# A change to a kernel

A Trainium2 kernel in raw Bass. Each change is traced through the code before it is run; then its result is given, and at the end why.

## The inputs

From the reference program:

~~~python
kernel_name = 'mk_flamingo_gated_d2_seqx_r4_36c070'
~~~

The reference program's inputs, by name, type and shape:

~~~text
x: float32 [8, 256, 512]
ctx_2048: float32 [8, 256, 512]
g_xattn: float32 [2]
g_ffn: float32 [2]
L0_ffn_w_gate_up: float32 [4096, 512]
L0_ffn_w_proj: float32 [512, 2048]
L1_xattn_q_w: float32 [512, 512]
L1_xattn_q_b: float32 [512]
L1_xattn_k_w: float32 [512, 512]
L1_xattn_k_b: float32 [512]
L1_xattn_v_w: float32 [512, 512]
L1_xattn_v_b: float32 [512]
L1_xattn_k_img_w: float32 [512, 512]
L1_xattn_k_img_b: float32 [512]
L1_xattn_v_img_w: float32 [512, 512]
L1_xattn_v_img_b: float32 [512]
L1_xattn_o_w: float32 [512, 512]
L1_xattn_o_b: float32 [512]
L1_xattn_norm_q_w: float32 [512]
L1_xattn_norm_k_w: float32 [512]
L1_xattn_norm_k_img_w: float32 [512]
L1_ffn_w_norm: float32 [512]
L1_ffn_w_gv: float32 [4096, 512]
L1_ffn_w_out: float32 [512, 2048]
~~~

## The kernel

This version passes the check below. Parts that the changes do not touch are left out, as marked.

~~~python
from collections import namedtuple
from contextlib import ExitStack
import concourse.bass as bass
from concourse import mybir
ALU = mybir.AluOpType
ACT = mybir.ActivationFunctionType
F32 = mybir.dt.float32
BF16 = mybir.dt.bfloat16
F16 = mybir.dt.float16
AX_X = mybir.AxisListType.X
P = 128
D = 512
KD = D // P
HID = 2048
KH = HID // P
NB = 8
S = 256
TB = S // P
NT = NB * TB
NH = 16
DH = D // NH
# ... lines 22 to 27 stand in the diff
W_STEP = W_COLS // NB
W_HALF = W_STEP // 2
LN_EPS = 1e-5
# ... lines 31 to 39 stand in the diff
    c_hik c_hiq c_lok c_loq c_stkk c_stkq c_stkkr c_stkqr c_sc c_scr c_mhl c_mt c_mtr c_st c_ex c_pv c_pvr c_po c_por c_xo
    d_ve d_rstd d_xn d_msx d_invx d_h d_tq d_q d_sv d_qt d_qtr d_g d_gu d_sg d_u d_so d_tu d_u16 d_ut d_utr d_y d_res
    d_tx d_xr
""".split())
class Own:
    def __init__(self, sem):
        self.sem, self.n = sem, 0
    def up(self):
        self.n += 1
        return self.sem, 1
    def now(self):
        return self.sem, self.n
class Ring:
    def __init__(self, banks, order):
        self.banks, self.order = banks, order
        assert len(order) % len(banks) == 0
        self.index = {o[0]: k for k, o in enumerate(order) if o}
    def bank(self, name):
        return self.banks[self.index[name] % len(self.banks)]
    def freed(self, name, turn):
        k = self.index[name]
        while True:
            k -= len(self.banks)
            if k < 0:
                k += len(self.order)
                turn -= 1
            if self.order[k]:
                _, sem, n, j, late = self.order[k]
                if turn < 0 or turn - late in range(NB):
                    return sem, n * max(0, turn - late) + j + 1 if turn >= 0 else 0
def views(arena, plan):
    out, at = {}, 0
# ... lines 72 to 87 left out
def part_of(split, t, high, inner):
    v = split[:, t, :].rearrange("p (h a c) -> p a h c", a=4, c=DH)
    at = 0 if high else (1 if inner else 2)
    return v[:, at:at + 3:2] if inner else v[:, at:at + 2]
def twice(src, t):
    v = src[:, t, :].rearrange("p (h c) -> p h c", c=DH)
    return bass.AP(tensor=v.tensor, offset=v.offset, ap=[v.ap[0], (0, 2), v.ap[1], v.ap[2]])
# ... lines 95 to 106 stand in the diff
        X = sb("X", [P, NT * D], F32)
        W0 = sb("W0", [P, W_COLS], BF16)
        W1 = sb("W1", [P, W_COLS], BF16)
        ARENA = sb("ARENA", [P, 16336], F32)
# ... lines 111 to 115 left out
        keep, kept = views(ARENA, KEEP)
        rest = ARENA[:, (kept + 31) // 32 * 8:]
        def area(a, plan):
            v, used = views(a, plan)
            assert used <= a.free_size() * 4, (used, a.free_size() * 4, plan)
# ... lines 121 to 133 stand in the diff
        w0f = W0[:, :].bitcast(F32)
        bufW = area(w0f, [("wq", (4, KD * D), F32), ("vec", (6, D), F32), ("sqj", (D,), F32), ("pt", (512,), F32)])
        bufC = area(rest, ATT + [("CT", (KD, S), F32), ("XT", (KD, S), F32), ("QF", (TB, D), F32), ("PT", (5, 512), F32)])
# ... lines 137 to 150 stand in the diff
        orderC += [(f"sc{u}", s.c_scr, 16, u, late) for u in range(4, 8)] + [("pjk1", s.c_kr, 2, 1, 0)]
        orderC += [(f"sc{u}", s.c_scr, 16, u, late) for u in range(8, 12)] + [("mt0", s.c_mtr, 2, 0, late)]
        orderC += [(f"sc{u}", s.c_scr, 16, u, late) for u in range(12, 16)] + [("mt1", s.c_mtr, 2, 1, late)]
# ... lines 154 to 158 left out
        ringC = Ring(banks[0:4], orderC + [None] * (-len(orderC) % 4))
        ringD = Ring(banks[4:7], [("ut0.0", s.d_utr, 4, 0, late), ("ut1.0", s.d_utr, 4, 1, late), ("qt0", s.d_qtr, 2, 0, 0),
                                  ("qt1", s.d_qtr, 2, 1, 0), ("ut0.1", s.d_utr, 4, 2, late), ("ut1.1", s.d_utr, 4, 3, late)])
        def xt_of(b, t):
            return X[:, (b * TB + t) * D:(b * TB + t + 1) * D]
# ... lines 164 to 169 stand in the diff
                if f < NB:
# ... lines 171 to 178 stand in the diff
                        sp.wait_ge(s.a_sg, max(0, 6 * (b - 1) + used))
                        sp.dma_start(scrA["raw0"][:, n, :],
                                     w0[:, b * W_STEP + n * W_HALF:b * W_STEP + (n + 1) * W_HALF]).then_inc(ld, 16)
                    for n in range(3):
                        sp.wait_ge(s.a_abs, (3 * b, max(0, 3 * b - 1), 3 * b + 1)[n])
                        sp.dma_start(scrA["raw1"][:, n % 2, :], w1[:, b * W_STEP + n * 1024:b * W_STEP + (n + 1) * 1024]
                                     ).then_inc((s.ld_w1a, s.ld_w1b)[n % 2], 16)
            sp.wait_ge(s.a_xo, 2 * NB)
            sp.wait_ge(s.a_abs, 3 * NB)
# ... lines 188 to 207 left out
        def tensor_program(pe):
            def turned(to, tiles, one):
                for k, tile in enumerate(tiles):
                    mm = pe.transpose(to[:, k * P:(k + 1) * P], tile, one)
                return mm
            def stacked(bank, src, g):
                for j in range(4):
                    for t in range(TB):
                        h = 4 * g + j
                        mm = pe.transpose(bank[:, j * S + t * P:j * S + (t + 1) * P], src[:, t, h * P:(h + 1) * P], keep["identh"])
                return mm
            def max_columns(bank, half):
# ... lines 220 to 315 stand in the diff
            def b_gate_up(b, t, n):
                j = 4 * t + n
                gb, ub = banks[2 * (n % 2)], banks[2 * (n % 2) + 1]
# ... lines 319 to 321 left out
                for bank, col, done in ((gb, n * D, s.b_g), (ub, HID + n * D, s.b_gu)):
                    for k in range(KD):
                        w = W0[:, k * 2 * HID + col:k * 2 * HID + col + D]
                        pe.matmul(bank[:, :], bufB["XH"][:, t, k * P:(k + 1) * P], w, start=(k == 0), stop=False)
                        mm = pe.matmul(bank[:, :], bufB["XL"][:, t, k * P:(k + 1) * P], w, start=False, stop=(k == KD - 1))
# ... lines 327 to 334 left out
            def b_project(b, t, quarters):
                pe.wait_ge(s.b_xy, 2 * b + t)
                for n in quarters:
                    pe.wait_ge(s.b_hl, 8 * b + 4 * t + n + 1)
                    for k in range(4 * n, 4 * n + 4):
                        w = W0[:, UP_AT + k * D:UP_AT + (k + 1) * D]
                        pe.matmul(banks[7][:, :], bufB["HH"][:, k * P:(k + 1) * P], w, start=(k == 0), stop=False)
                        mm = pe.matmul(banks[7][:, :], bufB["HL"][:, k * P:(k + 1) * P], w, start=False, stop=(k == KH - 1))
# ... lines 343 to 370 left out
            WQ = {o: bufW["wq"][:, n, :].rearrange("p (k d) -> p k d", k=KD) for n, o in enumerate("kvqo")}
            def c_product(turn, name, src, t, w):
                bank = ringC.bank(name)
                pe.wait_ge(*ringC.freed(name, turn))
                for k in range(KD):
                    mm = pe.matmul(bank[:, :], src[:, k, t * P:(t + 1) * P], WQ[w][:, k, :], start=(k == 0), stop=(k == KD - 1))
# ... lines 377 to 388 left out
            def c_turn_x(turn, f, t):
# ... lines 390 to 392 left out
                turned(ringC.bank(name), [bufC["xn"][:, t, k * P:(k + 1) * P] for k in range(KD)], keep["identf"]).then_inc(s.c_xt, 1)
            def c_stack_k(turn, f, g):
                pe.wait_ge(*ringC.freed(f"stk{g}k", turn))
                pe.wait_ge(s.c_lok, 2 * f + 2)
                stacked(as16(ringC.bank(f"stk{g}k"), F16), bufC["SQ"], g).then_inc(s.c_stkk, 1)
            def c_stack_q(turn, f, g):
                pe.wait_ge(*ringC.freed(f"stk{g}q", turn))
                pe.wait_ge(s.c_loq, 2 * f + 2)
                stacked(as16(ringC.bank(f"stk{g}q"), F16), bufC["SQ"], g).then_inc(s.c_stkq, 1)
# ... lines 402 to 414 stand in the diff
                pe.wait_ge(*ringC.freed(f"mt{half}", turn))
                pe.wait_ge(s.c_mhl, 2 * b + half + 1)
                max_columns(as16(ringC.bank(f"mt{half}"), BF16), half).then_inc(s.c_mt, 1)
            def c_probs(b, heads):
                QS, KS, MT, SEL = (bufC[n] for n in ("QS", "KS", "MT", "sel"))
                for h in heads:
                    bank = banks[4 + h % 2]
                    pe.wait_ge(s.c_ex, max(0, 16 * b + h - 1))
                    pe.wait_ge(s.c_mtr, 2 * b + h // HH + 1)
                    for kb in range(TB):
                        o = bank[:, kb * S:(kb + 1) * S]
                        pe.matmul(o, KS[:, h, kb * P:(kb + 1) * P], QS[:, h, :], start=True, stop=False)
                        mm = pe.matmul(o, SEL[:, h % HH * P:(h % HH + 1) * P], MT[:, h // HH, :], start=False, stop=True)
                    mm.then_inc(s.c_st, 1)
            def c_weigh(b, g):
# ... lines 430 to 433 left out
                for what in range(2):
                    for kb in range(TB):
                        for j in range(4):
                            h = 4 * g + j
                            lhs = keep["ones"] if what else bufC["V"][:, kb, h * HV:h * HV + DH]
                            mm = pe.matmul(bank[j * DH:(j + 1) * DH, what * S:(what + 1) * S], lhs, ptC[h % 6][:, kb * S:(kb + 1) * S],
# ... lines 440 to 522 left out
            def d_out_product(b, t, half):
                pe.wait_ge(s.d_res, 2 * b + t)
                pe.wait_ge(s.d_utr, 4 * b + 2 * t + half + 1)
                for k in range(KH // 2 * half, KH // 2 * (half + 1)):
                    mm = pe.matmul(banks[7][:, :], bufD["UT"][:, k * P:(k + 1) * P], W1[:, UP_AT + k * D:UP_AT + (k + 1) * D],
# ... lines 528 to 553 left out
                    d_out_product(b, 1, 0)
                    d_out_product(b, 1, 1)
# ... lines 556 to 562 stand in the diff
                act.wait_ge((s.ld_w0a, s.ld_w0b)[u // 3], 16 * (b + 1))
                act.wait_ge(s.a_t3, max(0, 6 * b + u - 1))
# ... lines 565 to 632 stand in the diff
                act.wait_ge(s.b_g, 8 * b + j + 1)
                act.activation(bufB["SG"][:, n % 2, :], banks[2 * (n % 2)][:, :], ACT.Silu).then_inc(s.b_sg, 1)
# ... lines 635 to 754 left out
            for turn in range(NB + 1):
# ... lines 756 to 775 left out
                    d_turn_u(b, 1)
                if front:
# ... lines 778 to 792 stand in the diff
            v.wait_ge(s.gate, 1)
            def stats(f, made):
                for t in range(TB):
                    bn = v.bn_stats(keep["stats"][:, t, :], xt_of(f, t))
                bn.then_inc(*own.up())
                v.wait_ge(*own.now())
                for t in range(TB):
                    bn = v.bn_aggr(keep["mv"][:, t, :], keep["stats"][:, t, :])
                bn.then_inc(*own.up())
# ... lines 802 to 806 left out
            def head_max(bank, t, heads, keys):
                return v.tensor_reduce(keep["NM"][:, t, heads[0]:heads[0] + len(heads)],
                                       bank[:, 0:len(heads) * keys].rearrange("p (a b) -> p a b", a=len(heads)),
                                       AX_X, ALU.max, negate=True)
            def max_parts(half):
                nm = keep["NM"][:, :, half * HH:(half + 1) * HH]
                hi, lo = (keep["MHL"][:, :, (2 * half + n) * HH:(2 * half + n + 1) * HH] for n in range(2))
                v.tensor_copy(hi, nm).then_inc(*own.up())
# ... lines 815 to 844 stand in the diff
                v.tensor_scalar(scrA["s"], banks[7][:, :], 1.0 / 64, 1e-8, ALU.mult, ALU.max).then_inc(s.a_s, 1)
                v.wait_ge(s.a_s, 6 * b + u + 1)
                v.wait_ge(s.a_t4, max(0, 6 * b + u - 1))
                v.tensor_tensor(scrA["t2"][:, k, :], scrA["s"], scrA["a"][:, k, :], ALU.subtract).then_inc(*own.up())
                v.scalar_tensor_tensor(out=scrA["m"][:, k, :], in0=scrA["s"], scalar=257.0 / 512, in1=scrA["a"][:, k, :],
# ... lines 850 to 910 stand in the diff
            for m, (a, z) in enumerate(((0, 16), (16, 24))):
                r = v.tensor_reduce(sc[:, m:m + 1], banks[0][:, a:z], AX_X, ALU.add)
            r.then_inc(*own.up())
            v.wait_ge(*own.now())
            for m, n in enumerate((KD * 2 * HID * P, KH * D * P)):
                r = v.tensor_scalar(sc[:, m:m + 1], sc[:, m:m + 1], 1.0 / n, 1e-5, ALU.mult, ALU.max)
            r.then_inc(*own.up())
            v.wait_ge(*own.now())
# ... lines 919 to 949 left out
                v.scalar_tensor_tensor(out=xt_of(b, t), in0=banks[7][:, :], scalar=keep["tgate"][:, 2:3], in1=xt_of(b, t),
                                       op0=ALU.mult, op1=ALU.add).then_inc(s.b_xy, 1)
# ... lines 952 to 1024 left out
                v.tensor_tensor(part_of(bufC["SQ"], t, False, False), twice(bufC["QF"], t), part_of(bufC["SQ"], t, True, False),
                                ALU.subtract).then_inc(s.c_lok, 1)
            def c_parts_q(f, t):
                v.wait_ge(s.c_qn, 2 * f + t + 1)
                v.wait_ge(s.c_hiq, 2 * f + t + 1)
                v.tensor_tensor(part_of(bufC["SQ"], t, False, True), twice(bufC["QF"], t), part_of(bufC["SQ"], t, True, True),
                                ALU.subtract).then_inc(s.c_loq, 1)
# ... lines 1032 to 1034 left out
                v.tensor_copy(bufC["KS"][:, 4 * g:4 * g + 4, :], as16(ringC.bank(f"stk{g}k"), F16).rearrange("p (a b) -> p a b", a=4)
                              ).then_inc(s.c_stkkr, 1)
            def c_values(f, t):
                v.wait_ge(s.c_pjv, 2 * f + t + 1)
                v.wait_ge(s.c_pv, 4 * f)
# ... lines 1040 to 1049 stand in the diff
                max_parts(half).then_inc(s.c_mhl, 1)
            def c_max_rows(b, half):
                v.wait_ge(s.c_st, max(0, 16 * (b - 1) + HH * half + HH))
                v.wait_ge(s.c_mt, 2 * b + half + 1)
                v.tensor_copy(bufC["MT"][0:NH, half, :], as16(ringC.bank(f"mt{half}"), BF16)[0:NH, 0:S]).then_inc(s.c_mtr, 1)
            def c_weigh(b, g):
                bank, OT = banks[6 + g % 2], bufC["OT"].rearrange("p a (b c) -> p (a b) c", c=S)
# ... lines 1057 to 1069 left out
                v.scalar_tensor_tensor(out=xt_of(b, t), in0=qf, scalar=keep["tgate"][:, 1:2], in1=xt_of(b, t),
                                       op0=ALU.mult, op1=ALU.add).then_inc(s.c_xo, 1)
# ... lines 1072 to 1245 left out
        def pool_program(pool):
            def inverse_root(to, src, n):
                return pool.tensor_tensor(to, src, keep["minus_half"][:, 0:n], ALU.pow)
            def a_quantise(b, u):
# ... lines 1250 to 1252 left out
                pool.tensor_tensor(scrA["t4"], scrA["t2"][:, k, :], scrA["m"][:, k, :], ALU.mult).then_inc(s.a_t4, 1)
                pool.wait_ge(s.a_t4, 6 * b + u + 1)
                pool.wait_ge(s.a_sg, 6 * b + u + 1)
                at = b * W_STEP + u * D
                pool.tensor_tensor(W0[:, at:at + D], scrA["t4"], scrA["sg"][:, k, :], ALU.mult).then_inc(s.a_r, 1)
            pool.wait_ge(s.const, 1)
# ... lines 1259 to 1270 stand in the diff
                    for u in range(6):
                        a_quantise(b, u)
            def b_inverse(b, t):
# ... lines 1274 to 1311 left out
def arrays_of(inputs):
# ... lines 1313 to 1317 left out
    r = np.arange(P)
    block = (r[:, None] // 64 == r[None, :] // 64).astype(np.float32)
    mask_s = np.where(r[None, :] > r[:, None], NEG, 0.0).astype(np.float32)
# ... lines 1321 to 1326 stand in the diff
        "x": f["x"].reshape(NT, P, D),
        "ctx": f["ctx_2048"].reshape(NT, P, D),
        "ctxT": f["ctx_2048"].transpose(2, 0, 1).reshape(KD, P, NB, S).transpose(1, 2, 0, 3).reshape(P, -1),
# ... lines 1330 to 1332 left out
        "wq": np.concatenate([on_parts(f[f"L1_xattn_{n}_w"]) for n in ("k_img", "v_img", "q", "o")], axis=1),
        "vec": np.broadcast_to(np.concatenate(rows), (P, 6 * D)),
# ... lines 1335 to 1340 stand in the diff
    import concourse.bacc as _bacc
    from concourse import mybir as _mybir
# ... lines 1343 to 1350 left out
~~~

## The check

Each version is built for the chip and then run in the instruction-level simulator with its race detector on. The run must end, and the outputs must be finite and agree with the reference within bounds. A version can fail by a data race, a semaphore race, a deadlock, NaN or inf, wrong values, a read of memory that it has not written, or a refusal by the build. The simulator fills memory that was never written with NaN and refuses most reads of bytes that still belong to an earlier tile.

## Change 1, to the kernel above

~~~diff
--- before.py
+++ after.py
@@ -22,6 +22,7 @@
 HH = NH // 2
 NG = NH // 4
 HV = DH + 1
+TRI = S + P
 SCALE = float(DH) ** -0.5
 W_COLS = KD * 2 * HID + KH * D
 UP_AT = KD * 2 * HID
@@ -31,9 +32,9 @@
 MAGIC = 1.5 * 2.0 ** 23
 NEG = -1e30
 Sems = namedtuple("Sems", """
-    ld_cst ld_x ld_ctx ld_w0a ld_w0b ld_w1a ld_w1b ld_wq ld_vec ld_wn ld_ct st_out0 st_out1
+    ld_cst ld_x ld_kt0 ld_kt1 ld_rv0 ld_rv1 ld_w0a ld_w0b ld_w1a ld_w1b ld_wq ld_vec ld_wn ld_ct st_out0 st_out1
     own const gate m_ones m_tot m_scl
-    a_ve a_rstd a_xn a_hik a_lok a_hiq a_loq a_stk a_stkr a_v33 a_sc a_scr a_mhl a_mt a_mtr a_st a_ex a_pv a_pvr a_xo
+    a_ve a_rstd a_xn a_xt a_xtr a_sc a_scr a_mhl a_mt a_mtr a_st a_ex a_pv a_pvr a_sum a_sumr a_ot a_otr a_xo
     a_ab a_sg a_gs a_s a_t3 a_t4 a_r a_abs
     b_ve b_rstd b_xn b_xt b_xh b_xl b_g b_gu b_sg b_h b_sq b_ms b_me b_inv b_hn b_ht b_hh b_hl b_y b_xy b_neg b_w1
     c_ve c_rstd c_xn c_xt c_xtr c_pjk c_pjq c_pjv c_kr c_qr c_vr c_kss c_qss c_kms c_qms c_kinv c_qinv c_kn c_qn
@@ -95,12 +96,14 @@
 def heads_of(v, kb):
     return v[:, kb, :].rearrange("p (h c) -> p h c", c=HV)
 def as16(bank, dt):
-    return bank[:, :].bitcast(dt)
-def units_of(causal):
-    if causal:
-        return [(0, (0, 1, 2, 3), P), (1, (0, 1), S), (1, (2, 3), S)]
-    return [(t, hs, S) for t in range(TB) for hs in ((0, 1), (2, 3))]
-def build(nc, x, ctx, ctxT, gates, w0, w1, wq, vec, wnorm, cst, sel, out):
+    return bank.bitcast(dt)
+def doubled(v):
+    return bass.AP(tensor=v.tensor, offset=v.offset, ap=[v.ap[0], (0, 2), v.ap[1]])
+def corners(bank):
+    return bank[:, 0:2 * S].rearrange("p (a b) -> p a b", a=2)[:, :, 0:P]
+def units_of():
+    return [(t, hs) for t in range(TB) for hs in ((0, 1), (2, 3))]
+def build(nc, x, ctx, ctxT, gates, w0, w1, wq, vec, wnorm, cst, sel, selq, out):
     with ExitStack() as stack:
         def sb(name, shape, dt):
             return stack.enter_context(nc.sbuf_tensor(name, shape, dt))
@@ -121,13 +124,16 @@
             return v
         ATT = [("sel", (HH * P,), BF16), ("MT", (2, S), BF16), ("QS", (NH, S), F16), ("KS", (NH, S), F16),
                ("SQ", (TB, 4 * D), F16), ("xn", (TB, D), F32), ("OT", (TB, D), F32), ("V", (TB, NH * HV), F32)]
-        bufA = area(rest, ATT + [("block", (P,), BF16), ("maskS", (P,), BF16), ("maskT", (P,), BF16),
-                                 ("raw", (TB, D), F32), ("PT", (8, 384), F32)])
+        bufA = area(rest, ATT[:2] + [("block", (P,), BF16), ("maskS", (P,), BF16), ("maskT", (P,), BF16), ("selq", (2, P), BF16),
+                                     ("count", (2, DH), F32), ("QT", (2 * KD, S), F32), ("KT", (2 * KD, S), F32),
+                                     ("RV", (2 * TB, D), F32), ("xn", (TB, D), F32), ("PT", (8, TRI), F32), ("OT", (KD, S), F32),
+                                     ("SS", (2, S), F32), ("tmp", (TB, D), F32), ("NM", (TB, NH), F32), ("MHL", (2 * TB, P), BF16),
+                                     ("MT", (2, S), BF16), ("rec", (TB, NH), F32)])
         w1f = W1[:, :].bitcast(F32)
-        scrA = area(w1f, [("raw0", (2, W_STEP // 2), F32), ("raw1", (2, 1024), F32), ("SK", (TB, 4 * D), F16),
+        scrA = area(w1f, [("raw0", (2, W_STEP // 2), F32), ("raw1", (2, 1024), F32),
                           ("a", (2, D), BF16), ("sg", (2, D), BF16), ("s", (D,), BF16), ("m", (2, D), BF16),
                           ("t2", (2, D), BF16), ("t4", (D,), BF16)])
-        pre = area(w1f, [("cst", (4 * P,), F32), ("sel", (HH * P,), F32)])
+        pre = area(w1f, [("cst", (4 * P,), F32), ("sel", (HH * P,), F32), ("selq", (2 * P,), F32)])
         bufB = area(rest, ATT[:2] + [("xn", (TB, D), F32), ("XH", (TB, D), F16), ("XL", (TB, D), F16), ("SG", (2, D), F32),
                                      ("h", (TB, HID), F32), ("HH", (KH * P,), F16), ("HL", (KH * P,), F16), ("sq", (D,), F32),
                                      ("raw", (2, 1024), F32), ("pos", (1024,), BF16), ("neg", (1024,), BF16)])
@@ -137,14 +143,15 @@
         bufD = area(w0f, [("SG", (2, D), F32), ("u", (TB, HID), F32), ("U16", (TB, HID), BF16), ("UT", (KH * P,), BF16), ("wn", (D,), F32)])
         bufD2 = area(rest, [("xn", (TB, D), F32), ("h", (TB, D), F32), ("q16", (TB, D), BF16), ("QT", (TB, D), BF16),
                             ("y", (TB, D), F32), ("tq", (D,), F32), ("xr", (D,), F32)])
-        ptA = [bufA["PT"][:, n, :] for n in range(8)]
         ptC = [bufC["PT"][:, n, :] for n in range(5)] + [bufW["pt"]]
-        banks = [stack.enter_context(nc.psum_tensor(f"bank{n}", [P, 512], F32)) for n in range(8)]
+        bank = stack.enter_context(nc.psum_tensor("bank", [P, 8, 512], F32))
+        banks = [bank[:, n, :] for n in range(8)]
         s = Sems(*[stack.enter_context(nc.semaphore("s_" + name)) for name in Sems._fields])
         late = 1
-        ringA = Ring(banks[0:4], [(f"sc{u}", s.a_scr, 12, u, late) for u in range(9)] + [("mt0", s.a_mtr, 2, 0, late)]
-                     + [(f"sc{u}", s.a_scr, 12, u, late) for u in range(9, 12)] + [("mt1", s.a_mtr, 2, 1, late)]
-                     + [(f"stk{k}", s.a_stkr, 8, k, 0) for k in range(8)] + [None] * 2)
+        ringA = Ring(banks[4:7], [("pv1", s.a_pvr, 2, 1, 2), ("sum1", s.a_sumr, 2, 1, 2), ("ot2", s.a_otr, 3, 0, 2),
+                                  ("ot0", s.a_otr, 3, 1, 2), ("ot1", s.a_otr, 3, 2, 2), ("mt0", s.a_mtr, 2, 0, 1),
+                                  ("pv0", s.a_pvr, 2, 0, 1), ("sum0", s.a_sumr, 2, 0, 1), ("xt0", s.a_xtr, 2, 0, 0),
+                                  ("xt1", s.a_xtr, 2, 1, 0), ("mt1", s.a_mtr, 2, 1, 1), None])
         ringB = Ring(banks[4:7], [(f"ht{j}", s.b_hl, 8, j, late) for j in range(8)]
                      + [(f"xt{t}", s.b_xl, 2, t, 0) for t in range(TB)] + [None] * 2)
         orderC = [(f"sc{u}", s.c_scr, 16, u, late) for u in range(4)] + [("pjk0", s.c_kr, 2, 0, 0)]
@@ -164,6 +171,7 @@
         def sync_program(sp):
             sp.dma_start(pre["cst"], cst).then_inc(s.ld_cst, 16)
             sp.dma_start(pre["sel"], sel).then_inc(s.ld_cst, 16)
+            sp.dma_start(pre["selq"], selq).then_inc(s.ld_cst, 16)
             sp.dma_start(keep["gate"], gates).then_inc(s.ld_cst, 16)
             for turn in range(NB + 1):
                 f, b = turn, turn - 1
@@ -171,8 +179,12 @@
                     sp.wait_ge(s.ld_x, 16 * f)
                     sp.dma_start(X[:, f * TB * D:(f + 1) * TB * D].rearrange("p (t d) -> p t d", t=TB),
                                  x[f * TB:(f + 1) * TB, :, :].rearrange("t p d -> p t d")).then_inc(s.ld_x, 16)
-                    sp.wait_ge(s.a_v33, 2 * f)
-                    sp.dma_start(bufA["raw"], ctx[f * TB:(f + 1) * TB, :, :].rearrange("t p d -> p t d")).then_inc(s.ld_ctx, 16)
+                    sp.wait_ge(s.a_st, max(0, 16 * (f - 1)))
+                    sp.dma_start(bufA["KT"][:, f % 2 * KD:(f % 2 + 1) * KD, :], ctxT[:, f * KD * S:(f + 1) * KD * S]
+                                 ).then_inc((s.ld_kt0, s.ld_kt1)[f % 2], 16)
+                    sp.wait_ge(s.a_pv, max(0, 2 * (f - 1)))
+                    sp.dma_start(bufA["RV"][:, f % 2 * TB:(f % 2 + 1) * TB, :], ctx[f * TB:(f + 1) * TB, :, :].rearrange("t p d -> p t d")
+                                 ).then_inc((s.ld_rv0, s.ld_rv1)[f % 2], 16)
                 if b >= 0:
                     sp.wait_ge(s.const, 1)
                     for n, (ld, used) in enumerate(((s.ld_w0a, 3), (s.ld_w0b, 6))):
@@ -220,96 +232,120 @@
                 for t in range(TB):
                     mm = pe.transpose(bank[0:NH, t * P:(t + 1) * P], keep["MHL"][:, t, half * NH:(half + 1) * NH], keep["identb"])
                 return mm
-            def a_scores(turn, b, g):
-                pe.wait_ge(s.a_stkr, 8 * b + 2 * g + 2)
-                for n, (t, heads, keys) in enumerate(units_of(True)):
-                    u = 3 * g + n
-                    bank = ringA.bank(f"sc{u}")
-                    pe.wait_ge(*ringA.freed(f"sc{u}", turn))
-                    for k, j in enumerate(heads):
-                        h = 4 * g + j
-                        o = bank[:, k * keys:(k + 1) * keys]
-                        pe.matmul(o, bufA["QS"][:, h, t * P:(t + 1) * P], bufA["KS"][:, h, 0:keys], start=True, stop=True)
-                        mm = pe.matmul(o[:, keys - P:keys], keep["identb"], bufA["maskS"], start=False, stop=True,
-                                       skip_group_check=True)
-                    mm.then_inc(s.a_sc, 1)
+            def part(v, j):
+                return v[j * DH:(j + 1) * DH]
+            def a_scores(b, g):
+                QT, KT = (bufA[n][:, b % 2 * KD + g, :] for n in ("QT", "KT"))
+                pe.wait_ge(s.a_xtr, 2 * b + 2)
+                pe.wait_ge((s.ld_kt0, s.ld_kt1)[b % 2], 16 * (b // 2 + 1))
+                pe.wait_ge(s.a_scr, max(0, 4 * b + g - g % 2))
+                pe.wait_ge(s.a_scr, 4 * b + g)
+                pe.wait_ge(s.a_ex, 16 * b + (g // 2) * 8)
+                for j in range(4):
+                    pe.matmul(corners(banks[j]), keep["identb"], doubled(bufA["maskS"]), start=True, stop=False, skip_group_check=True)
+                for t in range(TB):
+                    for j in range(4):
+                        mm = pe.matmul(banks[j][:, t * P:t * P + (t + 1) * P], part(QT, j)[:, t * P:(t + 1) * P], part(KT, j)[:, 0:(t + 1) * P],
+                                       start=False, stop=(t == 1), skip_group_check=True)
+                mm.then_inc(s.a_sc, 1)
             def a_max_turn(turn, b, half):
                 pe.wait_ge(*ringA.freed(f"mt{half}", turn))
                 pe.wait_ge(s.a_mhl, 2 * b + half + 1)
-                max_columns(as16(ringA.bank(f"mt{half}"), BF16), half).then_inc(s.a_mt, 1)
-            def a_probs(b, heads):
-                QS, KS, MT, SEL = (bufA[n] for n in ("QS", "KS", "MT", "sel"))
-                for h in heads:
-                    bank = banks[4 + h % 2]
-                    pe.wait_ge(s.a_ex, max(0, 16 * b + h - 1))
-                    pe.wait_ge(s.a_mtr, 2 * b + h // HH + 1)
+                bank = as16(ringA.bank(f"mt{half}"), BF16)
+                for t in range(TB):
+                    mm = pe.transpose(bank[:, t * P:(t + 1) * P], bufA["MHL"][:, 2 * half + t, :], keep["identb"])
+                mm.then_inc(s.a_mt, 1)
+            def a_probs(b, g):
+                QT, KT = (bufA[n][:, b % 2 * KD + g, :] for n in ("QT", "KT"))
+                SEL, MT = bufA["selq"][:, g % 2, :], bufA["MT"][:, g // 2, :]
+                pe.wait_ge(s.a_mtr, 2 * b + g // 2 + 1)
+                pe.wait_ge(s.a_scr, 4 * b + g // 2 * 2 + 2)
+                pe.wait_ge(s.a_ex, 16 * b + 4 * g)
+                for j in range(4):
+                    pe.matmul(corners(banks[j]), keep["identb"], doubled(bufA["maskT"]), start=True, stop=False, skip_group_check=True)
+                for kb in range(TB):
+                    at, q0 = kb * S, kb * P
+                    for j in range(4):
+                        pe.matmul(banks[j][:, at:at + S - q0], part(KT, j)[:, q0:q0 + P], part(QT, j)[:, q0:S], start=False, stop=False,
+                                  skip_group_check=True)
+                for kb in range(TB):
+                    at, q0 = kb * S, kb * P
+                    for j in range(4):
+                        mm = pe.matmul(banks[j][:, at:at + S - q0], part(SEL, j), part(MT, j)[:, q0:S], start=False, stop=True,
+                                       skip_group_check=True)
+                        if kb == 1:
+                            mm.then_inc(s.a_st, 1)
+            def a_weigh(turn, b, half):
+                RV = bufA["RV"][:, b % 2 * TB:(b % 2 + 1) * TB, :]
+                pv, total = ringA.bank(f"pv{half}"), ringA.bank(f"sum{half}")
+                pe.wait_ge(*ringA.freed(f"pv{half}", turn))
+                pe.wait_ge((s.ld_rv0, s.ld_rv1)[b % 2], 16 * (b // 2 + 1))
+                pe.wait_ge(s.a_ex, 16 * b + 8 * half + 8)
+                for n in range(2):
                     for kb in range(TB):
-                        q0 = kb * P
-                        o = bank[:, kb * S:kb * S + S - q0]
-                        pe.matmul(o, KS[:, h, kb * P:(kb + 1) * P], QS[:, h, q0:S], start=True, stop=False)
-                        pe.matmul(o, SEL[:, h % HH * P:(h % HH + 1) * P], MT[:, h // HH, q0:S], start=False, stop=True)
-                        mm = pe.matmul(o[:, 0:P], keep["identb"], bufA["maskT"], start=False, stop=True, skip_group_check=True)
-                    mm.then_inc(s.a_st, 1)
-            def a_weigh(b, g):
-                V, bank = bufA["V"], banks[6]
-                pe.wait_ge(s.a_pvr, 8 * b + 2 * g)
-                pe.wait_ge(s.a_v33, 2 * b + 2)
-                pe.wait_ge(s.a_ex, 16 * b + 4 * g + 4)
-                for t in range(TB):
-                    for j in range(4):
-                        h, col = 4 * g + j, (4 * t + j) * HV
-                        for kb in range(t + 1):
-                            at = kb * S + t * P - kb * P
-                            mm = pe.matmul(bank[:, col:col + HV], ptA[h % 8][:, at:at + P], V[:, kb, h * HV:(h + 1) * HV],
-                                           start=(kb == 0), stop=(kb == t))
+                        at, q0 = kb * S, kb * P
+                        for j in range(4):
+                            c = (2 * half + n) * P + j * DH
+                            mm = pe.matmul(part(pv, j)[:, n * S + q0:(n + 1) * S], RV[:, kb, c:c + DH], bufA["PT"][:, 4 * n + j, at:at + S - q0],
+                                           start=(kb == 0), stop=(kb == 1), skip_group_check=True)
                 mm.then_inc(s.a_pv, 1)
+                pe.wait_ge(*ringA.freed(f"sum{half}", turn))
+                for n in range(2):
+                    for kb in range(TB):
+                        at, q0 = kb * S, kb * P
+                        for j in range(4):
+                            mm = pe.matmul(part(total, j)[:, q0:S], bufA["count"][:, n, :], bufA["PT"][:, 4 * n + j, at:at + S - q0],
+                                           start=(kb == 0 and n == 0), stop=(kb == 1 and n == 1), skip_group_check=True)
+                mm.then_inc(s.a_sum, 1)
+            def a_turn_out(turn, b):
+                pe.wait_ge(*ringA.freed("ot2", turn))
+                pe.wait_ge(s.a_sumr, 2 * b + 2)
+                turned(ringA.bank("ot2"), [bufA["SS"][:, half, t * P:(t + 1) * P] for half in range(2) for t in range(TB)],
+                       keep["identf"]).then_inc(s.a_ot, 1)
+                pe.wait_ge(s.a_pvr, 2 * b + 2)
+                for t in range(TB):
+                    pe.wait_ge(*ringA.freed(f"ot{t}", turn))
+                    turned(ringA.bank(f"ot{t}"), [bufA["OT"][:, g, t * P:(t + 1) * P] for g in range(NG)], keep["identf"]).then_inc(s.a_ot, 1)
+            def a_turn_x(turn, f):
+                for t in range(TB):
+                    pe.wait_ge(*ringA.freed(f"xt{t}", turn))
+                    pe.wait_ge(s.a_xn, 2 * f + t + 1)
+                    turned(ringA.bank(f"xt{t}"), [bufA["xn"][:, t, k * P:(k + 1) * P] for k in range(KD)], keep["identf"]).then_inc(s.a_xt, 1)
             def a_group_sum(b, u):
                 pe.wait_ge(s.a_s, 6 * b + u)
                 pe.wait_ge(s.a_ab, 6 * b + u + 1)
                 pe.matmul(banks[7][:, :], bufA["block"], scrA["a"][:, u % 2, :], start=True, stop=True).then_inc(s.a_gs, 1)
-            def a_stacks(turn, f, g):
-                pe.wait_ge(*ringA.freed(f"stk{2 * g}", turn))
-                pe.wait_ge(s.a_loq, 2 * f + 2)
-                stacked(as16(ringA.bank(f"stk{2 * g}"), F16), bufA["SQ"], g).then_inc(s.a_stk, 1)
-                pe.wait_ge(*ringA.freed(f"stk{2 * g + 1}", turn))
-                pe.wait_ge(s.a_lok, 2 * f + 2)
-                stacked(as16(ringA.bank(f"stk{2 * g + 1}"), F16), scrA["SK"], g).then_inc(s.a_stk, 1)
             pe.wait_ge(s.const, 1)
-            for turn in range(NB + 1):
-                f, b = turn, turn - 1
-                if b >= 0:
-                    a_scores(turn, b, 0)
-                    a_scores(turn, b, 1)
+            for turn in range(NB + 2):
+                f, b, e = turn, turn - 1, turn - 2
+                front, back, end = f < NB, b in range(NB), e in range(NB)
+                if back:
+                    a_scores(b, 0)
+                if end:
+                    a_weigh(turn, e, 1)
+                if back:
                     a_group_sum(b, 0)
-                    a_scores(turn, b, 2)
+                    a_scores(b, 1)
+                if end:
+                    a_turn_out(turn, e)
+                if back:
                     a_max_turn(turn, b, 0)
-                    a_scores(turn, b, 3)
-                    a_probs(b, range(0, 4))
+                    a_probs(b, 0)
+                    a_group_sum(b, 1)
+                    a_probs(b, 1)
+                    a_weigh(turn, b, 0)
+                    a_scores(b, 2)
+                    a_group_sum(b, 2)
+                if front:
+                    a_turn_x(turn, f)
+                if back:
+                    a_scores(b, 3)
+                    a_group_sum(b, 3)
                     a_max_turn(turn, b, 1)
-                    a_probs(b, range(4, 8))
-                    a_weigh(b, 0)
-                    a_group_sum(b, 1)
-                    a_probs(b, range(8, 12))
-                    a_weigh(b, 1)
-                    a_group_sum(b, 2)
-                    a_probs(b, range(12, 14))
-                if f < NB:
-                    a_stacks(turn, f, 0)
-                if b >= 0:
-                    a_probs(b, range(14, 16))
-                    a_group_sum(b, 3)
-                    a_weigh(b, 2)
-                if f < NB:
-                    a_stacks(turn, f, 1)
-                if b >= 0:
+                    a_probs(b, 2)
                     a_group_sum(b, 4)
-                    a_weigh(b, 3)
-                if f < NB:
-                    a_stacks(turn, f, 2)
-                if b >= 0:
+                    a_probs(b, 3)
                     a_group_sum(b, 5)
-                if f < NB:
-                    a_stacks(turn, f, 3)
             pe.wait_ge(s.m_ones, 1)
             pe.wait_ge(s.a_abs, 3 * NB)
             pe.matmul(banks[0][:, 0:24], bufB["xn"][:, 0, 0:P], keep["abs_sum"], start=True, stop=True).then_inc(s.m_tot, 1)
@@ -402,13 +438,13 @@
             def c_scores(turn, b, g):
                 pe.wait_ge(s.c_stkqr, 4 * b + g + 1)
                 pe.wait_ge(s.c_stkkr, 4 * b + g + 1)
-                for n, (t, heads, keys) in enumerate(units_of(False)):
+                for n, (t, heads) in enumerate(units_of()):
                     u = 4 * g + n
                     bank = ringC.bank(f"sc{u}")
                     pe.wait_ge(*ringC.freed(f"sc{u}", turn))
                     for k, j in enumerate(heads):
                         h = 4 * g + j
-                        mm = pe.matmul(bank[:, k * keys:(k + 1) * keys], bufC["QS"][:, h, t * P:(t + 1) * P], bufC["KS"][:, h, 0:keys],
+                        mm = pe.matmul(bank[:, k * S:(k + 1) * S], bufC["QS"][:, h, t * P:(t + 1) * P], bufC["KS"][:, h, :],
                                        start=True, stop=True)
                     mm.then_inc(s.c_sc, 1)
             def c_max_turn(turn, b, half):
@@ -556,7 +592,7 @@
         def scalar_program(act):
             def copy(to, src):
                 return act.activation(to, src, ACT.Copy)
-            act.wait_ge(s.ld_cst, 48)
+            act.wait_ge(s.ld_cst, 64)
             act.activation(keep["tgate"], keep["gate"], ACT.Tanh).then_inc(s.gate, 1)
             def a_signs(b, u):
                 raw, v = scrA["raw0"][:, u // 3, (u % 3) * D:(u % 3 + 1) * D], u % 2
@@ -565,68 +601,52 @@
                 act.activation(scrA["a"][:, v, :], raw, ACT.Abs).then_inc(s.a_ab, 1)
                 act.wait_ge(s.a_r, max(0, 6 * b + u - 1))
                 act.activation(scrA["sg"][:, v, :], raw, ACT.Sign).then_inc(s.a_sg, 1)
-            def a_keys(f):
-                act.wait_ge(s.ld_ctx, 16 * (f + 1))
-                act.wait_ge(s.a_stk, 8 * f)
-                for t in range(TB):
-                    copy(part_of(scrA["SK"], t, True, False), twice(bufA["raw"], t)).then_inc(s.a_hik, 1)
+            def a_probs(b, g):
+                for j in range(4):
+                    h = 4 * g + j
+                    act.wait_ge(s.a_sum, 2 * b + g // 2)
+                    act.wait_ge(s.a_st, 16 * b + h + 1)
+                    act.activation(bufA["PT"][:, h % 8, :], banks[j][:, 0:TRI], ACT.Exp, scale=SCALE).then_inc(s.a_ex, 1)
+            def a_weighed(b, half):
+                act.wait_ge(s.a_ot, 3 * b)
+                act.wait_ge(s.a_pv, 2 * b + half + 1)
+                copy(bufA["OT"][:, 2 * half:2 * half + 2, :], ringA.bank(f"pv{half}").rearrange("p (a b) -> p a b", a=2)).then_inc(s.a_pvr, 1)
+                act.wait_ge(s.a_sum, 2 * b + half + 1)
+                copy(bufA["SS"][:, half, :], ringA.bank(f"sum{half}")[:, 0:S]).then_inc(s.a_sumr, 1)
             def a_queries(f, t):
-                act.wait_ge(s.a_xn, 2 * f + t + 1)
-                act.wait_ge(s.a_stk, max(0, 8 * f - 1))
-                copy(part_of(bufA["SQ"], t, True, True), twice(bufA["xn"], t)).then_inc(s.a_hiq, 1)
-            def a_probs(b, heads):
-                for h in heads:
-                    act.wait_ge(s.a_pv, max(0, 4 * b + (h - 8) // 4 + 1))
-                    act.wait_ge(s.a_st, 16 * b + h + 1)
-                    act.activation(ptA[h % 8][:, 0:384], banks[4 + h % 2][:, 0:384], ACT.Exp, scale=SCALE).then_inc(s.a_ex, 1)
-            def a_stacks(f, g):
-                act.wait_ge(s.a_st, max(0, 16 * (f - 1) + 4 * g + 4))
-                for k, to in ((2 * g, bufA["QS"]), (2 * g + 1, bufA["KS"])):
-                    act.wait_ge(s.a_stk, 8 * f + k + 1)
-                    copy(to[:, 4 * g:4 * g + 4, :], as16(ringA.bank(f"stk{k}"), F16).rearrange("p (a b) -> p a b", a=4)
-                         ).then_inc(s.a_stkr, 1)
+                act.wait_ge(s.a_st, max(0, 16 * (f - 1)))
+                act.wait_ge(s.a_xt, 2 * f + t + 1)
+                copy(bufA["QT"][:, f % 2 * KD:(f % 2 + 1) * KD, t * P:(t + 1) * P], ringA.bank(f"xt{t}").rearrange("p (a b) -> p a b", a=KD)
+                     ).then_inc(s.a_xtr, 1)
             def a_abs_sum(b, n):
                 raw = scrA["raw1"][:, n % 2, :]
                 act.wait_ge((s.ld_w1a, s.ld_w1b)[n % 2], 16 * ((2 * b + 1, b + 1, 2 * b + 2)[n]))
                 act.activation(raw, raw, ACT.Abs, accum_out=keep["abs_sum"][:, 3 * b + n:3 * b + n + 1]).then_inc(s.a_abs, 1)
             act.wait_ge(s.const, 1)
-            for turn in range(NB + 1):
-                f, b = turn, turn - 1
-                front, back = f < NB, b >= 0
+            for turn in range(NB + 2):
+                f, b, e = turn, turn - 1, turn - 2
+                front, back, end = f < NB, b in range(NB), e in range(NB)
                 if back:
                     a_signs(b, 0)
-                if front:
-                    a_keys(f)
+                if end:
+                    a_weighed(e, 1)
                 if back:
                     a_signs(b, 1)
-                    a_probs(b, range(0, 8))
+                    a_probs(b, 0)
+                    a_signs(b, 2)
+                    a_probs(b, 1)
+                    a_weighed(b, 0)
+                    a_signs(b, 3)
                 if front:
                     a_queries(f, 0)
-                if back:
-                    a_probs(b, range(8, 10))
-                if front:
                     a_queries(f, 1)
                 if back:
-                    a_probs(b, range(10, 12))
-                    a_signs(b, 2)
-                    a_probs(b, range(12, 14))
-                if front:
-                    a_stacks(f, 0)
-                if back:
-                    a_signs(b, 3)
-                    a_probs(b, range(14, 16))
+                    a_probs(b, 2)
                     a_signs(b, 4)
-                    a_abs_sum(b, 0)
-                if front:
-                    a_stacks(f, 1)
-                if back:
+                    a_probs(b, 3)
                     a_signs(b, 5)
-                    a_abs_sum(b, 1)
-                if front:
-                    a_stacks(f, 2)
-                    a_stacks(f, 3)
-                if back:
-                    a_abs_sum(b, 2)
+                    for n in range(3):
+                        a_abs_sum(b, n)
             def b_gate_up(b, t, n):
                 j = 4 * t + n
                 act.wait_ge(s.b_h, max(0, 8 * b + j - 1))
@@ -778,15 +798,19 @@
                     d_value_gate(f, 0, 3)
         def vector_program(v):
             own = Own(s.own)
-            for kb in range(TB):
-                v.memset(heads_of(bufA["V"], kb)[:, :, DH], 1.0)
-            v.wait_ge(s.ld_cst, 48)
+            v.memset(bufA["MHL"].rearrange("p a b -> p (a b)"), 0.0)
+            v.memset(bufA["count"].rearrange("p a b -> p (a b)"), 0.0).then_inc(*own.up())
+            v.wait_ge(*own.now())
+            for n in range(2):
+                v.memset(bufA["count"][:, n, n:n + 1], 1.0)
+            v.wait_ge(s.ld_cst, 64)
             c = pre["cst"]
             for n, to in enumerate((keep["identf"], bufA["block"], bufA["maskS"], bufA["maskT"])):
                 v.tensor_copy(to, c[:, n * P:(n + 1) * P])
             v.tensor_copy(keep["identb"], c[:, 0:P])
             v.tensor_copy(keep["identh"], c[:, 0:P])
             v.tensor_copy(bufA["sel"], pre["sel"])
+            v.tensor_copy(bufA["selq"].rearrange("p a b -> p (a b)"), pre["selq"])
             v.memset(keep["minus_half"], -0.5)
             v.memset(keep["ones"], 1.0)
             v.memset(bufA["MT"].rearrange("p a b -> p (a b)"), 0.0).then_inc(s.const, 1)
@@ -815,30 +839,43 @@
                 v.wait_ge(*own.now())
                 return v.tensor_tensor(lo, nm, hi, ALU.subtract)
             def a_scores(b, g):
-                for n, (t, heads, keys) in enumerate(units_of(True)):
-                    u = 3 * g + n
-                    v.wait_ge(s.a_sc, 12 * b + u + 1)
-                    head_max(ringA.bank(f"sc{u}"), t, [4 * g + j for j in heads], keys).then_inc(s.a_scr, 1)
+                NM = bufA["NM"][:, :, 8 * (g // 2):8 * (g // 2) + 8].rearrange("p t (j n) -> p t j n", n=2)
+                v.wait_ge(s.a_sc, 4 * b + g + 1)
+                for t in range(TB):
+                    got = v.tensor_reduce(NM[:, t, :, g % 2], bank[:, 0:4, t * P:t * P + (t + 1) * P], AX_X, ALU.max, negate=True)
+                got.then_inc(s.a_scr, 1)
             def a_max_parts(b, half):
-                v.wait_ge(s.a_scr, 12 * b + 6 * half + 6)
+                nm = bufA["NM"][:, :, 8 * half:8 * half + 8].rearrange("p t (j n) -> p t j n", n=2)
+                hi, lo = (bufA["MHL"][:, 2 * half:2 * half + 2, :].rearrange("p t (j c) -> p t j c", c=DH)[:, :, :, 2 * n:2 * n + 2]
+                          for n in range(2))
+                v.wait_ge(s.a_scr, 4 * b + 2 * half + 2)
                 v.wait_ge(s.a_mt, max(0, 2 * (b - 1) + half + 1))
-                max_parts(half).then_inc(s.a_mhl, 1)
+                v.tensor_copy(hi, nm).then_inc(*own.up())
+                v.wait_ge(*own.now())
+                v.tensor_tensor(lo, nm, hi, ALU.subtract).then_inc(s.a_mhl, 1)
             def a_max_rows(b, half):
-                v.wait_ge(s.a_st, max(0, 16 * (b - 1) + HH * half + HH))
+                v.wait_ge(s.a_st, max(0, 16 * (b - 1) + 8 * half + 8))
                 v.wait_ge(s.a_mt, 2 * b + half + 1)
-                v.tensor_copy(bufA["MT"][0:NH, half, :], as16(ringA.bank(f"mt{half}"), BF16)[0:NH, 0:S]).then_inc(s.a_mtr, 1)
-            def a_weigh(b, g):
-                bank, OT = banks[6], bufA["OT"]
-                v.wait_ge(s.a_pv, 4 * b + g + 1)
-                got = bank[:, 0:TB * 4 * HV].rearrange("p (n c) -> p n c", c=HV)
-                rec = keep["rec"][:, g % 2, :]
-                v.reciprocal(rec, got[:, :, DH]).then_inc(*own.up())
-                v.wait_ge(*own.now())
-                for t in range(TB):
-                    r = rec[:, 4 * t:4 * t + 4]
+                v.tensor_copy(bufA["MT"][:, half, :], as16(ringA.bank(f"mt{half}"), BF16)[:, 0:S]).then_inc(s.a_mtr, 1)
+            def a_finish(b):
+                rec = bufA["rec"]
+                v.wait_ge(s.a_ot, 3 * b + 1)
+                for t in range(TB):
+                    sums = ringA.bank("ot2").rearrange("p (a t j c) -> p a t j c", a=2, t=TB, c=DH)[:, :, t, :, 0:2]
+                    got = v.reciprocal(rec[:, t, :].rearrange("p (a n j) -> p a n j", a=2, n=2), sums.rearrange("p a j n -> p a n j"))
+                got.then_inc(s.a_otr, 1)
+                v.wait_ge(s.a_otr, 3 * b + 1)
+                for t in range(TB):
+                    r = rec[:, t, :]
                     r = bass.AP(tensor=r.tensor, offset=r.offset, ap=[r.ap[0], r.ap[1], (0, DH)])
-                    v.tensor_tensor(OT[:, t, g * P:(g + 1) * P].rearrange("p (j c) -> p j c", c=DH), got[:, 4 * t:4 * t + 4, 0:DH], r,
-                                    ALU.mult).then_inc(s.a_pvr, 1)
+                    v.wait_ge(s.a_ot, 3 * b + t + 2)
+                    v.wait_ge(s.a_xo, max(0, 2 * (b - 1) + t + 1))
+                    v.tensor_tensor(bufA["tmp"][:, t, :].rearrange("p (h c) -> p h c", c=DH),
+                                    ringA.bank(f"ot{t}").rearrange("p (h c) -> p h c", c=DH), r, ALU.mult).then_inc(s.a_otr, 1)
+                v.wait_ge(s.a_otr, 3 * b + 3)
+                for t in range(TB):
+                    v.scalar_tensor_tensor(out=xt_of(b, t), in0=bufA["tmp"][:, t, :], scalar=keep["tgate"][:, 0:1], in1=xt_of(b, t),
+                                           op0=ALU.mult, op1=ALU.add).then_inc(s.a_xo, 1)
             def a_quantise(b, u):
                 k = u % 2
                 v.wait_ge(s.a_gs, 6 * b + u + 1)
@@ -850,61 +887,36 @@
                                        op0=ALU.mult, op1=ALU.is_lt).then_inc(*own.up())
                 v.wait_ge(*own.now())
                 v.tensor_tensor(scrA["t2"][:, k, :], scrA["a"][:, k, :], scrA["t2"][:, k, :], ALU.add).then_inc(s.a_t3, 1)
-            def a_queries(f, t):
-                v.wait_ge(s.a_xn, 2 * f + t + 1)
-                v.wait_ge(s.a_hiq, 2 * f + t + 1)
-                v.tensor_tensor(part_of(bufA["SQ"], t, False, True), twice(bufA["xn"], t), part_of(bufA["SQ"], t, True, True),
-                                ALU.subtract).then_inc(s.a_loq, 1)
-            for turn in range(NB + 1):
-                f, b = turn, turn - 1
-                front, back = f < NB, b >= 0
+            for turn in range(NB + 2):
+                f, b, e = turn, turn - 1, turn - 2
+                front, back, end = f < NB, b in range(NB), e in range(NB)
                 if back:
                     a_scores(b, 0)
                     a_scores(b, 1)
                     a_max_parts(b, 0)
-                    a_scores(b, 2)
-                    a_max_rows(b, 0)
-                    a_scores(b, 3)
-                    a_max_parts(b, 1)
                 if front:
                     v.wait_ge(s.ld_x, 16 * (f + 1))
                     stats(f, s.a_ve)
                 if back:
-                    a_max_rows(b, 1)
+                    a_max_rows(b, 0)
                     a_quantise(b, 0)
-                if front:
-                    v.wait_ge(s.a_hiq, 2 * f)
+                if end:
+                    a_finish(e)
+                if front:
+                    v.wait_ge(s.a_xt, 2 * f)
                     v.wait_ge(s.a_rstd, f + 1)
                     for t in range(TB):
                         normed(f, t, bufA["xn"]).then_inc(s.a_xn, 1)
                 if back:
-                    a_weigh(b, 0)
-                if front:
-                    a_queries(f, 0)
-                if back:
                     a_quantise(b, 1)
-                if front:
-                    a_queries(f, 1)
-                if back:
-                    a_weigh(b, 1)
+                    a_scores(b, 2)
                     a_quantise(b, 2)
+                    a_scores(b, 3)
+                    a_max_parts(b, 1)
                     a_quantise(b, 3)
-                    a_weigh(b, 2)
+                    a_max_rows(b, 1)
                     a_quantise(b, 4)
-                    a_weigh(b, 3)
-                if front:
-                    v.wait_ge(s.ld_ctx, 16 * (f + 1))
-                    v.wait_ge(s.a_pv, 4 * f)
-                    v.wait_ge(s.a_lok, 2 * f + 2)
-                    for kb in range(TB):
-                        v.tensor_copy(heads_of(bufA["V"], kb)[:, :, 0:DH],
-                                      bufA["raw"][:, kb, :].rearrange("p (h c) -> p h c", c=DH)).then_inc(s.a_v33, 1)
-                if back:
                     a_quantise(b, 5)
-                    v.wait_ge(s.a_pvr, 8 * b + 8)
-                    for t in range(TB):
-                        v.scalar_tensor_tensor(out=xt_of(b, t), in0=bufA["OT"][:, t, :], scalar=keep["tgate"][:, 0:1],
-                                               in1=xt_of(b, t), op0=ALU.mult, op1=ALU.add).then_inc(s.a_xo, 1)
             v.memset(bufB["xn"][:, 0, 0:P], 1.0).then_inc(s.m_ones, 1)
             v.wait_ge(s.m_tot, 1)
             sc = keep["wscale"]
@@ -1040,10 +1052,10 @@
                 v.tensor_tensor(heads_of(bufC["V"], t)[:, :, 0:DH], ringC.bank(f"pjv{t}")[:, :].rearrange("p (h c) -> p h c", c=DH),
                                 VB.rearrange("p (h c) -> p h c", c=DH), ALU.add).then_inc(s.c_vr, 1)
             def c_scores(b, g):
-                for n, (t, heads, keys) in enumerate(units_of(False)):
+                for n, (t, heads) in enumerate(units_of()):
                     u = 4 * g + n
                     v.wait_ge(s.c_sc, 16 * b + u + 1)
-                    head_max(ringC.bank(f"sc{u}"), t, [4 * g + j for j in heads], keys).then_inc(s.c_scr, 1)
+                    head_max(ringC.bank(f"sc{u}"), t, [4 * g + j for j in heads], S).then_inc(s.c_scr, 1)
             def c_max_parts(b, half):
                 v.wait_ge(s.c_scr, 16 * b + 8 * half + 8)
                 v.wait_ge(s.c_mt, max(0, 2 * (b - 1) + half + 1))
@@ -1259,12 +1271,6 @@
             for turn in range(NB + 1):
                 f, b = turn, turn - 1
                 if f < NB:
-                    pool.wait_ge(s.ld_ctx, 16 * (f + 1))
-                    pool.wait_ge(s.a_stk, 8 * f)
-                    for t in range(TB):
-                        pool.wait_ge(s.a_hik, 2 * f + t + 1)
-                        pool.tensor_tensor(part_of(scrA["SK"], t, False, False), twice(bufA["raw"], t),
-                                           part_of(scrA["SK"], t, True, False), ALU.subtract).then_inc(s.a_lok, 1)
                     pool.wait_ge(s.a_ve, f + 1)
                     inverse_root(keep["rstd"], keep["ve"], TB).then_inc(s.a_rstd, 1)
                 if b >= 0:
@@ -1321,6 +1327,10 @@
     sel = np.zeros((P, HH, P), np.float32)
     for h in range(HH):
         sel[h, h] = sel[HH + h, h] = 1.0
+    selq = np.zeros((P, 2, P), np.float32)
+    for j in range(4):
+        for g in range(2):
+            selq[DH * j + g, g] = selq[DH * j + 2 + g, g] = 1.0
     rows = [f["L1_xattn_" + n] for n in ("k_img_b", "v_img_b", "q_b", "o_b", "norm_q_w", "norm_k_img_w")]
     gates = np.concatenate([f["g_xattn"], f["g_ffn"]])
     a = {
@@ -1335,6 +1345,7 @@
         "wnorm": np.broadcast_to(f["L1_ffn_w_norm"], (P, D)),
         "cst": np.concatenate([eye, block, mask_s, mask_s.T], axis=1),
         "sel": sel.reshape(P, HH * P),
+        "selq": selq.reshape(P, 2 * P),
     }
     return {k: np.ascontiguousarray(v) for k, v in a.items()}
 def kernel(**inputs):
~~~

### Trace

1. The hunks, in order.
   - Constants: `TRI = 384`. The semaphore list drops the hi/lo/stack set and adds `ld_kt0/1`, `ld_rv0/1`, `a_xt`, `a_xtr`, `a_sum`, `a_sumr`, `a_ot` and `a_otr`.
   - Helpers: `as16` on an AP, `doubled`, `corners`, `units_of`; `build` takes `selq`.
   - `bufA`: a new plan that keeps `ATT[:2]` and adds a second entry called `"MT"`. `scrA` loses `SK`; `pre` gains `selq`.
   - PSUM: one tensor `[P, 8, 512]`. `ringA` moves to banks 4 to 6, with banks 0 to 3 for scores and probabilities.
   - Sync: loads for `KT` and `RV`, double-buffered.
   - PE, Act, Vector: phase A rewritten over `NB + 2` turns.
   - Phase C: only the `units_of` signature changes.
   - Pool: the `SK` block goes. Host: `selq` is added.

2. Space.
   - `bufA`: 2048+1024+768+512+256 = 4608. `QT`, `KT`, `RV` add 24576 (29184), `xn` 4096 (33280), `PT` 12288 (45568), `OT` 4096, `SS` 2048, `tmp` 4096 (55808), `NM` 128, `MHL` 1024, `MT` 1024, `rec` 128, giving 58112.
   - `bufC` in the same `rest` takes 40064+12288+10240 = 62592 and passes its assert, so 58112 fits.
   - PSUM is 8 banks of 2 KiB, exactly full as before.

3. Do the accumulation bits in `a_scores` hold?
   - `corners(banks[j])` is columns 0:128 and 256:384, written with `start=True`, which clears the bank's bits.
   - t=0 adds on 0:128. t=1 writes 128:384, overwriting 128:256 where the bits are clear and adding on 256:384, the diagonal block.
   - `a_probs` puts kb=0 at 0:256 and kb=1 at 256:384; both diagonal blocks are corners. The later `SEL` pass adds everywhere.
   - This agrees with the `first_mm` rule in the Trainium skill's PSUM page. Closed.

4. Do PE writes meet readers in banks 0 to 3?
   - `a_scores(b,0)` waits `a_ex >= 16b`, g=1 waits `a_scr >= 4b+1`, and g=2 waits `a_ex >= 16b+8`.
   - `a_probs(b,g)` waits `a_scr` for both groups of the half and `a_ex >= 16b+4g`.
   - Act reads bank j only after the `a_st` increment on that bank's last write. Each row tile j has its own bank. Closed by those waits.

5. Ring order.
   - Twelve entries on three banks: pv1 4, sum1 5, ot2 6, ot0 4, ot1 5, mt0 6, pv0 4, sum0 5, xt0 6, xt1 4, mt1 5. PE issues them in that order.
   - Turn 1: pv0 steps back past ot0 (turn-2 = -1) and pv1 to xt1 of turn 0, so it waits `a_xtr >= 2`.
   - Turn 9: pv1 steps back to xt1 of turn 8 (8 is out of range), then to pv0 of b=7, so it waits `a_pvr >= 15`.
   - ot2, ot0 and ot1 hold j = 0, 1, 2, as `a_finish` increments `a_otr`. Closed.

6. Double buffers.
   - For f=2 `KT` waits `a_st >= 16`, which is b=0 finished, and `RV` waits `a_pv >= 2`.
   - `QT` waits `a_st >= 16(f-1)`. `PT` waits `a_sum >= 2b + g//2`; g=0 needs `a_weigh(b-1,1)` done. `OT` and `SS` wait `a_ot >= 3b`.
   - Each covers the previous reader.

7. Is there a cycle?
   - Sync in turn f waits `a_pv >= 2(f-1)` before it loads raw0 for f-1. PE reaches `a_weigh(f-2,1)` after `a_scores(f-1,0)`, which needs `KT` and `QT` of f-1 (turn f-1) and `a_ex` of the previous block. No raw0 is needed.
   - PE `a_group_sum(b,2)` before `a_turn_x` waits `a_s >= 6b+2`, from `a_quantise(b,1)`, which follows `normed` on Vector. `normed` waits only `a_xt >= 2f`, the previous turn.
   - Act `a_signs(b,3)` needs `a_r` of quantise 1, available. In turn 9 only weigh, turn-out and finish remain. No cycle.

8. Heads and sums.
   - `count[:, n, :]` puts the sum at row 32j+n. After transposing, `sums` is column 32j+n for half a, and `rec` index 8a+4n+j equals h. `selq` rows 32j+g and 32j+2+g match the hi and lo columns `2n:2n+2` of `MHL`.
   - `MHL` is zeroed whole first, and `bufA["MT"]` is copied on all 128 partitions. Phase A values close.

9. Who writes `MT` for phase C?
   - `bufA` is `ATT[:2]` = (sel, MT), then later another `("MT", (2, S), BF16)`. `views` builds `out, at = {}, 0`. Its body is left out, but a dictionary under one name holds one view, and a plain assignment leaves the later one.
   - By the sums of step 2, the later `MT` begins at byte 56960 of `rest`; the first is at 2048.
   - `v.memset(bufA["MT"]..., 0.0)` was formerly the zeroing of bytes 2048:3072, which `bufC["MT"]` shares through `ATT`. Now it lands at 56960.

10. Does anything else fill bytes 2048:3072 on partitions 16 to 127?
   - In `bufA` no other entry covers them. `bufB` keeps `ATT[:2]` reserved and its `xn` begins at 3072.
   - `c_max_rows` writes `bufC["MT"][0:NH, half, :]`, partitions 0 to 15 only.
   - The printed lines show no other writer. The vector lines opening phase C are left out, but the reservation of `sel` and `MT` across `bufB` points to a single initialisation.

11. Who reads them? `c_probs` at b=0, h=0 issues `pe.matmul(o, SEL[:, ...P], MT[:, 0, :], start=False, stop=True)` over all 128 partitions. `SEL` is zero on rows 16 to 127, but 0 times the NaN fill is NaN. `bufC["sel"]` is sound, since `bufA["sel"]` is still at offset 0. Phase A never touches the old place, so it is clean up to here.

12. Remaining places.
   - The ones column of `V` is gone, and C reads `V` only in `h*HV:h*HV+DH` and uses `keep["ones"]`.
   - `ld_cst` has four DMAs against the wait of 64.
   - `bufB["xn"]` memset at 3072 covers `block` and `maskS`, whose last PE reads precede the awaited `a_gs` and `a_sc`.

13. Weighing. The phase A rewrite closes on its waits. The one fault is the duplicated name, which moves the zeroing away from `bufC["MT"]`; it is certain on every schedule if the view table keeps the later entry. The forecast is NaN from the first cross-attention probabilities of phase C. It could be labelled a read of unwritten memory.

Verdict before the run: it produces NaN or inf (chance of passing: 20 in 100).

### Result

The version deadlocked.

~~~text
DeadlockException: Deadlock detected!
simulate(): machine quiescent with 8 timeline(s) still parked — deadlock:
  Core 0: PE waits for DVE, DVE waits for PE.
  Core 0: PE is stuck at I-3931 (EventSemaphore, just before kernel.py:256): s_a_otr (Sem139) is 0 and must be >= 1. DVE I-12723 (Reciprocal, kernel.py:865) would add 1, but comes 7 instructions after I-12712, where DVE is stuck; 23 more instructions would add to it.
  Core 0: DVE is stuck at I-12712 (TensorCopy, kernel.py:859): s_a_mt (Sem130) is 2 and must be >= 3. PE I-3933 (Matmult, kernel.py:256) would add 1, but comes 2 instructions after I-3931, where PE is stuck; 13 more instructions would add to it.
  Core 0: ACT is stuck at I-969 (Activation, kernel.py:609): s_a_st (Sem132) is 16 and must be >= 17. PE I-3953 (Matmult, kernel.py:274) would add 1, but comes 20 instructions after I-3931, where PE is stuck; 111 more instructions would add to it.
  Core 0: PL is stuck at I-344 (EventSemaphore, just before kernel.py:1265): s_a_t3 (Sem145) is 6 and must be >= 7. DVE I-12720 (TensorTensor, kernel.py:889) would add 1, but comes 5 instructions after I-12712, where DVE is stuck; 41 more instructions would add to it.
  Core 0: SP is stuck at I-95 (DMACopy, kernel.py:196): s_a_abs (Sem148) is 3 and must be >= 4. ACT I-1047 (Activation, kernel.py:624) would add 1, but comes 50 instructions after I-969, where ACT is stuck; 20 more instructions would add to it.
~~~

## Trying a fix

PE is stuck in `a_max_turn(2, 1, 0)`. `mt0` is entry 5 of `ringA`, so `freed` steps back to `ot2`, whose lag of 2 gives turn 0 and `s_a_otr` >= 1. Only `a_finish(0)` supplies that, through the reciprocal at kernel.py:865. Vector calls `a_finish(e)` after `a_max_rows(b, 0)`, and there it is stuck on `s_a_mt` >= 3, which PE raises only after the ring wait. Each engine waits for the other; ACT, PL and SP queue behind them. Step 7 missed this cycle. The repair here finishes block e before asking for the turned maxima of block b: that keeps the ring order, and PE issues `a_turn_out` before `a_max_turn`. Steps 9 to 11 also hold a second fault, the repeated `"MT"` entry in `bufA`; dropping the later entry puts the zeroing back where `bufC["MT"]` lies.

~~~diff
--- before.py
+++ after.py
@@ -129,5 +129,5 @@
                                      ("RV", (2 * TB, D), F32), ("xn", (TB, D), F32), ("PT", (8, TRI), F32), ("OT", (KD, S), F32),
                                      ("SS", (2, S), F32), ("tmp", (TB, D), F32), ("NM", (TB, NH), F32), ("MHL", (2 * TB, P), BF16),
-                                     ("MT", (2, S), BF16), ("rec", (TB, NH), F32)])
+                                     ("rec", (TB, NH), F32)])
         w1f = W1[:, :].bitcast(F32)
         scrA = area(w1f, [("raw0", (2, W_STEP // 2), F32), ("raw1", (2, 1024), F32),
@@ -898,9 +898,9 @@
                     v.wait_ge(s.ld_x, 16 * (f + 1))
                     stats(f, s.a_ve)
+                if end:
+                    a_finish(e)
                 if back:
                     a_max_rows(b, 0)
                     a_quantise(b, 0)
-                if end:
-                    a_finish(e)
                 if front:
                     v.wait_ge(s.a_xt, 2 * f)
~~~

`a_finish(e)` now needs only `a_turn_out`, which PE issues before `a_max_turn(b, 0)`, and the Act copies of `a_weighed(e, 1)`, so the cycle opens. The plan of `bufA` shrinks by the 1024 bytes of step 2. Phase A leaves finite values in rows 16 to 127 of `MT`, which the zero rows of `sel` cancel in phase C. The remaining risk is a race or a wrong value in the rewritten phase, where the run has passed only the first block. Chance of passing: 80 in 100.

The patched version passed the check.

The run confirms the build, the end of the run, the race checks and the values; the patched version was not run on a chip. It cures the cycle and keeps the whole change. It orders somewhat more than the cycle asks: `a_max_rows(b, 0)` now follows both X updates of block e, though `mt0` needs the reciprocals alone. The forecast's "needs only" leaves out `a_finish`'s wait on `a_xo`, met by the previous block. "the run has passed only the first block" is also false: `a_finish(0)` had not run. That the repeated `"MT"` was a fault rests on the left-out body of `views`, and no run tested that edit alone.

## Why change 1 failed

The rule is from the code: an in-order program cannot pass its own wait, so the increment that frees a bank must stand, in its engine's order, before any wait on what is then written to that bank.

Before the change `mt0` was entry 9 of four banks and followed `sc5`. Vector freed that bank in `a_scores(b, 1)`, ahead of `a_max_rows(b, 0)`. A chip would hang too, since these are real semaphore waits; the hang page of the Trainium skill names unsatisfiable semaphore waits as a cause (not run).

The trace in hindsight. Step 7 is wrong in "No cycle". It followed group sums, `normed` and the loads, but never `a_max_turn(turn, b, 0)` against `a_max_rows(b, 0)` and `a_finish(e)`. It also said that `normed` "waits only `a_xt >= 2f`", though the code waits `a_rstd >= f + 1` there as well, and `a_finish(e)` stands before it in the queue. Step 5 listed "ot2 6" and "mt0 6" in one bank and closed after computing `freed` only for pv0 and pv1. Step 13 repeats the error in "The phase A rewrite closes on its waits" and "The one fault is the duplicated name", so the verdict of NaN or inf missed the deadlock.

The second fault, in steps 9 to 11, is the double `"MT"` name. The patched version drops the later entry, so the memset of `bufA["MT"]` covers bytes 2048:3072 whatever `views` does with a repeated name. A failure from it is likely but was never seen: the deadlock comes in phase A, before phase C, and the only later run had both edits. The byte sums of step 2 recount correctly.

To carry over. When a ring of banks is reordered or a pipeline turn is added, compute `freed` for every entry in the first turn where all parts run, and in the turns at both ends where some parts are missing. Then compare the engine that frees the bank, in its own issue order, with any wait it meets before that on the entry being issued, or on later work of the engine that issues it.
